# A change to a kernel

A Trainium2 kernel in Tile for eight cores. Each change is traced through the code before it is run; then its result is given, and at the end why.

## The inputs

From the reference program:

~~~python
kernel_name = 'mk_xattn_ffn_d1_seqx_r4_293de5'
~~~

The reference program's inputs, by name, type and shape, before any split over the cores:

~~~text
x: bfloat16 [2, 512, 512]
ctx_2048: bfloat16 [2, 1024, 512]
L0_xattn_Wq: bfloat16 [512, 512]
L0_xattn_bq: bfloat16 [512]
L0_xattn_Wkv: bfloat16 [512, 1024]
L0_xattn_bkv: bfloat16 [1024]
L0_xattn_Wp: bfloat16 [512, 512]
L0_xattn_bp: bfloat16 [512]
L0_ffn_Wg: bfloat16 [8, 512, 512]
L0_ffn_Wu: bfloat16 [8, 512, 512]
L0_ffn_Wd: bfloat16 [8, 512, 512]
L0_ffn_Wr: bfloat16 [512, 8]
L0_ffn_temperature: bfloat16 [1]
~~~

## The kernel

This version passes the check below.

~~~python
import numpy as np
import concourse.bass as bass
import concourse.tile as tile
from concourse import mybir
F32 = mybir.dt.float32
F16 = mybir.dt.float16
BF = mybir.dt.bfloat16
ACT = mybir.ActivationFunctionType
OP = mybir.AluOpType
AX = mybir.AxisListType
RG = [list(range(8))]
H, HD, D = 16, 32, 512
MAGIC = 12582912.0
LN255 = float(np.log(255.0))
QSCALE = float(1.0 / np.sqrt(np.float32(HD)))
CENTER = float(1.0 / np.e)
LOWER = float(np.float32(0.5 - np.log(4.0 / 3.0)))
UPPER = 0.5
L255H = float(np.float16(LN255))
L255L = LN255 - L255H
def input_shard_spec():
    return {
        "L0_ffn_Wg": ("hbm", None, None),
        "L0_ffn_Wu": ("hbm", None, None),
        "L0_ffn_Wd": ("hbm", None, None),
    }
def kernel(tc, ins, outs):
    nc = tc.nc
    V, G, A, T, S = nc.vector, nc.gpsimd, nc.scalar, nc.tensor, nc.sync
    x = ins["x"][:].flatten_outer_dims()
    ctx = ins["ctx_2048"][:].flatten_outer_dims()
    out = outs[0][:].flatten_outer_dims()
    E = mybir.EngineType
    from contextlib import ExitStack
    with ExitStack() as es:
        sb = es.enter_context(tc.sbuf_pool(name="sb", bufs=1))
        wk = es.enter_context(tc.sbuf_pool(name="wk", bufs=2))
        eb = es.enter_context(tc.sbuf_pool(name="eb", bufs=3))
        pa = es.enter_context(tc.psum_pool(name="pa", bufs=2))
        pb = es.enter_context(tc.psum_pool(name="pb", bufs=3))
        pv = es.enter_context(tc.psum_pool(name="pv", bufs=1))
        es.enter_context(tc.manual_schedule(engines={E.PE, E.DVE, E.Activation, E.SP}))
        ctx_sb = [wk.tile([128, 4, D], BF, name="ctx", bufs=3) for c in range(3)]
        def load_ctx(eng, c, t0, t1):
            eng.dma_start(out=ctx_sb[c][:, t0:t1],
                          in_=ctx[c * 512 + t0 * 128:c * 512 + t1 * 128].rearrange("(t p) f -> p t f", p=128))
        load_ctx(A, 0, 0, 2)
        bq_sb = sb.tile([1, D], BF, name="bq_sb")
        A.dma_start(out=bq_sb[:], in_=ins["L0_xattn_bq"][:].unsqueeze(0))
        pid = nc.sync.partition_id()
        x_sb = sb.tile([128, D], BF, name="x_sb")
        S.dma_start(out=x_sb[:], in_=x[bass.ds(pid * 128, 128), :])
        wq_sb = sb.tile([128, 4, D], BF, name="wq_sb")
        S.dma_start(out=wq_sb[:], in_=ins["L0_xattn_Wq"][:].rearrange("(k p) f -> p k f", p=128))
        wkv = ins["L0_xattn_Wkv"][:].rearrange("(k p) f -> p k f", p=128)
        wkv_sb = sb.tile([128, 4, 2, 64], BF, name="wkv_sb")
        bkv_sb = sb.tile([1, 2, 64], BF, name="bkv_sb")
        for a in range(2):
            S.dma_start(out=wkv_sb[:, :, a], in_=wkv[:, :, bass.ds(a * D + pid * 64, 64)])
        load_ctx(S, 0, 2, 4)
        for a in range(2):
            S.dma_start(out=bkv_sb[:, a], in_=ins["L0_xattn_bkv"][:].unsqueeze(0)[:, bass.ds(a * D + pid * 64, 64)])
        for c in range(1, 4):
            if c == 3:
                ctx_sb.append(wk.tile([128, 4, D], BF, name="ctx", bufs=3))
            load_ctx(S, c, 0, 4)
        bp_sb = sb.tile([1, D], BF, name="bp_sb")
        S.dma_start(out=bp_sb[:], in_=ins["L0_xattn_bp"][:].unsqueeze(0))
        tmp_sb = sb.tile([128, 1], BF, name="tmp_sb")
        S.dma_start(out=tmp_sb[:], in_=ins["L0_ffn_temperature"][:].unsqueeze(0).to_broadcast([128, 1]))
        wr_sb = sb.tile([128, 4, 8], BF, name="wr_sb")
        S.dma_start(out=wr_sb[:], in_=ins["L0_ffn_Wr"][:].rearrange("(k p) f -> p k f", p=128))
        half_tab = nc.inline_tensor(np.array([[r % 2] for r in range(8)], np.float32), name="half_tab")
        eh = sb.tile([128, 1], F32, name="eh")
        S.dma_start(out=eh[:], in_=half_tab[:][bass.ds(pid, 1), :].to_broadcast([128, 1]))
        dm = sb.tile([128, D], F16, name="dm")
        V.memset(dm[:], 0.0)
        id16 = sb.tile([128, 128], F16, name="id16")
        idb = sb.tile([128, 128], BF, name="idb")
        id32 = sb.tile([128, 128], F32, name="id32")
        for t in (idb, id16, id32):
            V.memset(t[:], 0.0)
            G.affine_select(out=t[:], in_=t[:], pattern=[[-1, 128]], compare_op=OP.not_equal, fill=1.0,
                            base=0, channel_multiplier=1)
        onesb = sb.tile([1, 128], BF, name="onesb")
        V.memset(onesb[:], 1.0)
        mhalf = sb.tile([128, 1], F32, name="mhalf")
        V.memset(mhalf[:], -0.5)
        qaug = sb.tile([128, 8, 2, 64], F16, name="qaug")
        G.memset(qaug[:], 0.0)
        kaug = sb.tile([128, 16, 2, 64], F16, name="kaug")
        nmz = [sb.tile([128, 2, 64], F16, name=f"nmz{t}") for t in range(2)]
        G.memset(kaug[:, :, :, 32:64], 0.0)
        G.memset(kaug[:, :, :, 32:34], 1.0)
        G.memset(kaug[:, :, :, 34:35], L255H)
        G.memset(kaug[:, :, :, 35:36], L255L)
        for t in range(2):
            G.memset(nmz[t][:], 0.0)
            G.memset(nmz[t][:, :, 34:36], 1.0)
        ltri = sb.tile([128, 8, 8], F32, name="ltri")
        G.memset(ltri[:], 0.0)
        G.affine_select(out=ltri[:], in_=ltri[:], pattern=[[-1, 8], [1, 8]], compare_op=OP.is_ge, fill=1.0,
                        base=0, channel_multiplier=0)
        ones32 = sb.tile([64, 128], F32, name="ones32")
        V.memset(ones32[:], 1.0)
        ones16 = sb.tile([128, 32], F16, name="ones16")
        V.memset(ones16[:], 1.0)
        def warm(n):
            w = pb.tile([128, D], F32, name="warm", tag="pb")
            for _ in range(n):
                T.matmul(w[:], dm[:, 0:128], dm[:], start=True, stop=True)
        def bank(pool, tag, shape, dt=F32, name="ps"):
            return pool.tile(shape, dt, name=name, tag=tag)
        def ln_stats(src, tag):
            st = wk.tile([128, 6], F32, name=f"st{tag}")
            V.bn_stats(out=st[:], in_=src)
            mv = wk.tile([128, 2], F32, name=f"mv{tag}")
            V.bn_aggr(out=mv[:], in_=st[:])
            ve = wk.tile([128, 1], F32, name=f"ve{tag}")
            G.tensor_scalar(out=ve[:], in0=mv[:, 1:2], scalar1=1e-5, scalar2=None, op0=OP.add)
            rs = wk.tile([128, 1], F32, name=f"rs{tag}")
            G.tensor_tensor(out=rs[:], in0=ve[:], in1=mhalf[:], op=OP.pow)
            return mv, rs
        def ln_apply(src, dst, mv, rs):
            V.tensor_scalar(out=dst, in0=src, scalar1=mv[:, 0:1], scalar2=rs[:], op0=OP.subtract, op1=OP.mult)
        def quant_a(ps, shape, pre, tag):
            n = shape[:-1]
            am = wk.tile(n, F32, name=f"am{tag}")
            V.tensor_reduce(out=am[:], in_=ps, axis=AX.X, op=OP.max, apply_absolute_value=True)
            s = wk.tile(n, F32, name=f"qs{tag}")
            V.tensor_scalar(out=s[:], in0=am[:], scalar1=pre / 127.0, scalar2=1e-8, op0=OP.mult, op1=OP.max)
            r = wk.tile(n, F32, name=f"qr{tag}")
            V.reciprocal(out=r[:], in_=s[:])
            if pre != 1.0:
                V.tensor_scalar(out=r[:], in0=r[:], scalar1=pre, scalar2=None, op0=OP.mult)
            ax = len(n)
            tq = wk.tile(shape, F32, name=f"tq{tag}")
            V.tensor_tensor(out=tq[:], in0=ps, in1=r[:].unsqueeze(ax).to_broadcast(shape), op=OP.mult)
            V.tensor_scalar(out=tq[:], in0=tq[:], scalar1=MAGIC, scalar2=MAGIC, op0=OP.add, op1=OP.subtract)
            return tq, s[:].unsqueeze(ax).to_broadcast(shape)
        def quant_b(dst, tq, s):
            V.tensor_tensor(out=dst, in0=tq[:], in1=s, op=OP.mult)
        ctxT, ctps, kvps = {}, {}, {}
        kTf = sb.tile([128, 2048], F16, name="kTf")
        vg = sb.tile([128, 16, 64], F16, name="vg")
        def ctx_transpose(c, t0=0, t1=4):
            if t0 == 0:
                ctps[c] = bank(pa, "pa", [128, 4, 512], BF, "ptc")
            for k in range(4):
                for t in range(t0, t1):
                    T.transpose(ctps[c][:, k, t * 128:(t + 1) * 128], ctx_sb[c][:, t, k * 128:(k + 1) * 128], idb[:])
        def ctx_copy(c, eng, k0, k1):
            if c not in ctxT:
                ctxT[c] = wk.tile([128, 4, 512], BF, name="ctxT")
            eng(out=ctxT[c][:, k0:k1], in_=ctps[c][:, k0:k1])
        def kv_proj(c):
            if c % 2 == 0:
                kvps[c // 2] = bank(pa, "pa", [128, 8, 2, 64], name="kv")
            ps = kvps[c // 2][:, (c % 2) * 4:(c % 2) * 4 + 4]
            T.matmul(ps, onesb[:], bkv_sb[:].unsqueeze(1).to_broadcast([1, 4, 2, 64]), start=True, stop=False,
                     skip_group_check=True)
            for t in range(4):
                for k in range(4):
                    T.matmul(ps[:, t], ctxT[c][:, k, t * 128:(t + 1) * 128], wkv_sb[:, k], start=False,
                             stop=(t == 3 and k == 3), skip_group_check=True)
            A.copy(out=vg[:, c * 4:c * 4 + 4], in_=ps[:, :, 1])
        def k_quant(b):
            t, s_ = quant_a(kvps[b][:, :, 0].rearrange("p t (h d) -> p t h d", d=HD), [128, 8, 2, HD], 1.0, "k")
            quant_b(kaug[:, b * 8:b * 8 + 8, :, 0:HD], t, s_)
        def k_transpose(c):
            p = bank(pb, "pb", [128, 4, 128], F16, "ktp")
            for t in range(4):
                T.transpose(p[:, t], kaug[:, c * 4 + t].rearrange("p h c -> p (h c)"), id16[:])
            A.copy(out=kTf[:, c * 512:(c + 1) * 512], in_=p[:].rearrange("p t f -> p (t f)"))
        warm(8)
        mv1, rs1 = ln_stats(x_sb[:], "1")
        xn = sb.tile([128, D], F16, name="xn")
        ln_apply(x_sb[:], xn[:], mv1, rs1)
        xnT = sb.tile([128, 4, 128], F16, name="xnT")
        ctx_transpose(0, 0, 2)
        warm(3)
        pt = bank(pb, "pb", [128, 4, 128], F16, "ptx")
        for k in range(4):
            T.transpose(pt[:, k], xn[:, k * 128:(k + 1) * 128], id16[:])
        V.tensor_copy(out=xnT[:], in_=pt[:])
        warm(1)
        qp = bank(pb, "pb", [128, D], name="qp")
        T.matmul(qp[:], onesb[:], bq_sb[:], start=True, stop=False)
        for k in range(4):
            T.matmul(qp[:], xnT[:, k], wq_sb[:, k], start=False, stop=(k == 3))
        ctx_transpose(0, 2, 4)
        ctx_copy(0, A.copy, 0, 4)
        tq, sq = quant_a(qp[:].rearrange("p (h d) -> p h d", d=HD), [128, 16, HD], QSCALE, "q")
        quant_b(qaug[:].rearrange("p r h c -> p (r h) c")[:, :, 0:HD], tq, sq)
        ctx_transpose(1)
        ctx_copy(1, A.copy, 0, 2)
        ctx_copy(1, V.tensor_copy, 2, 4)
        kv_proj(0)
        qtp = bank(pb, "pb", [128, 8, 128], F16, "qtp")
        for r in range(8):
            T.transpose(qtp[:, r], qaug[:, r].rearrange("p h c -> p (h c)"), id16[:])
        qts = sb.tile([128, 8, 128], F16, name="qts")
        V.tensor_copy(out=qts[:], in_=qtp[:])
        qTa = sb.tile([128, 8, 128], F16, name="qTa")
        with tc.collective(replica_groups=RG, sems=1, shared_outs=[qTa[:]]) as cc:
            inc = cc.remote_dma_broadcast_einops(qTa[:], qts[:], remote_sem=cc.sems[0], rearrange="R p S f -> S p R f")
            cc.wait_inc(cc.sems[0], inc, acquire=[qTa[:]])
        kv_proj(1)
        ctx_transpose(2)
        ctx_copy(2, A.copy, 0, 2)
        ctx_copy(2, V.tensor_copy, 2, 4)
        k_quant(0)
        ctx_transpose(3)
        ctx_copy(3, A.copy, 0, 4)
        kv_proj(2)
        k_transpose(0)
        k_transpose(1)
        kv_proj(3)
        k_quant(1)
        k_transpose(2)
        k_transpose(3)
        wp_sb = sb.tile([128, 4, D], BF, name="wp_sb")
        G.tensor_copy(out=wp_sb[0:1, 0, 0:1], in_=qTa[0:1, 0, 0:1])
        S.dma_start(out=wp_sb[:], in_=ins["L0_xattn_Wp"][:].rearrange("(r p) f -> p r f", p=128))
        xr = []
        for s in range(2):
            t = sb.tile([128, D], BF, name=f"xr{s}")
            S.dma_start(out=t[:], in_=x[bass.ds(s * 512 + (pid // 2) * 128, 128), :])
            xr.append(t)
        wg_sb = sb.tile([128, 4, 4, D], BF, name="wg_sb")
        wu_sb = sb.tile([128, 4, 4, D], BF, name="wu_sb")
        wd_sb = sb.tile([128, 4, 4, D], BF, name="wd_sb")
        for e in range(4):
            for t, n in ((wg_sb, "L0_ffn_Wg"), (wu_sb, "L0_ffn_Wu"), (wd_sb, "L0_ffn_Wd")):
                S.dma_start(out=t[:, e], in_=ins[n][e].rearrange("(k p) f -> p k f", p=128))
        ats = [sb.tile([128, 8, 64], F16, name=f"ats{s}") for s in range(2)]
        vq = sb.tile([128, 16, 64], F16, name="vq")
        sv = sb.tile([128, 1], F32, name="sv")
        V.memset(sv[:], 1.0)
        NT = 8
        NC = 4 * NT
        LEAD = 6
        bps = {}
        pas, nms, qtbs, ets, rts, accs, c16s = {}, {}, {}, {}, {}, {}, {}
        def afill(m):
            if m >= NC:
                return
            i, j = divmod(m, 4)
            pas[m] = bank(pa, "pa", [128, 2, 512], name="pA")
            for h in range(2):
                T.matmul(pas[m][:, h], qTa[64 * h:64 * h + 64, i], kTf[64 * h:64 * h + 64, j * 512:j * 512 + 512],
                         start=True, stop=True)
        def red(m):
            if m >= NC:
                return
            i, j = divmod(m, 4)
            if j == 0:
                nms[i] = wk.tile([128, 2, 4], F32, name="nm4", bufs=3)
            V.tensor_reduce(out=nms[i][:, :, j:j + 1], in_=pas.pop(m)[:], axis=AX.X, op=OP.max, negate=True)
        def negmax(i):
            V.tensor_reduce(out=nmz[i % 2][:, :, 32:33], in_=nms[i][:], axis=AX.X, op=OP.min)
        def qtr(i):
            qt = bank(pb, "pb", [128, 128], name="qt")
            T.matmul(qt[:], nmz[i % 2][:].rearrange("p h c -> p (h c)"), id16[:], start=True, stop=False)
            T.matmul(qt[:], id16[:], qTa[:, i], start=False, stop=True)
            qtbs[i] = wk.tile([128, 128], F16, name="qTb")
            A.copy(out=qtbs[i][:], in_=qt[:])
        def bfill(n):
            i, j = divmod(n, 4)
            if j % 2 == 0:
                ets[n // 2] = eb.tile([128, 2, 2, 4, 128], F16, name="e")
            ps = [bank(pb, "pb", [128, 4, 128], name="pB") for h in range(2)]
            for c in range(4):
                for h in range(2):
                    k0 = (j * 4 + c) * 128
                    T.matmul(ps[h][:, c], kTf[64 * h:64 * h + 64, k0:k0 + 128], qtbs[i][64 * h:64 * h + 64, :],
                             start=True, stop=True)
            bps[n] = ps
        def bexp(n):
            for h in range(2):
                A.activation(out=ets[n // 2][:, n % 2, h], in_=bps[n][h][:], func=ACT.Exp)
            bps.pop(n)
        def rnd(u):
            rts[u] = eb.tile([128, 2, 2, 4, 128], F16, name="r")
            V.tensor_scalar(out=rts[u][:], in0=ets[u][:], scalar1=MAGIC, scalar2=MAGIC, op0=OP.add, op1=OP.subtract)
        def pvmm(n):
            if n < 0:
                return
            i, j = divmod(n, 4)
            if j == 0:
                accs[i] = bank(pv, "acc", [128, 128], name="acc")
            acc, e, r = accs[i], ets[n // 2], rts[n // 2]
            for c in range(4):
                kt = j * 4 + c
                for h in range(2):
                    T.matmul(acc[32 * h:32 * h + 32], vq[:, kt, 32 * h:32 * h + 32], r[:, n % 2, h, c],
                             start=(kt == 0), stop=(kt == 15), tile_position=(0, 32 * h), skip_group_check=True)
                    T.matmul(acc[64 + 32 * h:96 + 32 * h], ones16[:], e[:, n % 2, h, c],
                             start=(kt == 0), stop=(kt == 15), tile_position=(0, 64 + 32 * h), skip_group_check=True)
        pvss, acts = {}, {}
        def evac(i):
            pvss[i] = wk.tile([128, 128], F32, name="pvs")
            A.activation(out=pvss[i][:], in_=accs[i][:], func=ACT.Copy, scale=sv[:])
        def fin(i):
            acts[i] = bank(pb, "pb", [128, 128], name="acT")
            T.transpose(acts[i][:], pvss[i][:], id32[:])
        def norm(i):
            acT = acts[i]
            dst = ats[i // 4][:, 2 * (i % 4):2 * (i % 4) + 2]
            rec = wk.tile([128, 2], F32, name="rec")
            V.reciprocal(out=rec[:], in_=acT[:, 64:128:32])
            V.tensor_scalar(out=rec[:], in0=rec[:], scalar1=1e-8, scalar2=None, op0=OP.max)
            V.tensor_tensor(out=dst.rearrange("p e (h c) -> p e h c", c=32),
                            in0=acT[:, 0:64].rearrange("p (h c) -> p h c", c=32).unsqueeze(1).to_broadcast([128, 2, 2, 32]),
                            in1=rec[:].unsqueeze(1).unsqueeze(3).to_broadcast([128, 2, 2, 32]), op=OP.mult)
        v3 = vg[:]
        def quant_v():
            vam = wk.tile([128, 64], F32, name="vam")
            V.tensor_reduce(out=vam[:], in_=v3.rearrange("p k c -> p c k"), axis=AX.X, op=OP.max, apply_absolute_value=True)
            vtp = bank(pb, "pb", [64, 128], name="vtp")
            T.transpose(vtp[:], vam[:], id32[:])
            yield
            vmx = wk.tile([64, 1], F32, name="vmx")
            V.tensor_reduce(out=vmx[:], in_=vtp[:], axis=AX.X, op=OP.max)
            V.tensor_scalar(out=sv[0:64], in0=vmx[:], scalar1=1.0 / 127.0, scalar2=1e-8, op0=OP.mult, op1=OP.max)
            yield
            rsv = wk.tile([64, 1], F32, name="rsv")
            V.reciprocal(out=rsv[:], in_=sv[0:64])
            yield
            dg = wk.tile([64, 64], F32, name="dg")
            V.tensor_scalar(out=dg[:], in0=id32[0:64, 0:64], scalar1=rsv[:], scalar2=None, op0=OP.mult)
            vbp = bank(pb, "pb", [128, 64], name="vbp")
            T.matmul(vbp[:], ones32[:], dg[:], start=True, stop=True)
            yield
            vbs = wk.tile([128, 64], F32, name="vbs")
            V.tensor_copy(out=vbs[:], in_=vbp[:])
            yield
            vt = wk.tile([128, 16, 64], F32, name="vt", bufs=1)
            V.tensor_tensor(out=vt[:], in0=v3, in1=vbs[:].unsqueeze(1).to_broadcast([128, 16, 64]), op=OP.mult)
            yield
            V.tensor_scalar(out=vq[:], in0=vt[:], scalar1=MAGIC, scalar2=MAGIC, op0=OP.add, op1=OP.subtract)
        rtmp = sb.tile([128, 1], F32, name="rtmp")
        V.reciprocal(out=rtmp[:], in_=tmp_sb[:])
        V.tensor_scalar(out=rtmp[:], in0=rtmp[:], scalar1=0.5, scalar2=None, op0=OP.mult)
        ehc = sb.tile([128, 1], F32, name="ehc")
        V.tensor_scalar(out=ehc[:], in0=eh[:], scalar1=-1.0, scalar2=1.0, op0=OP.mult, op1=OP.add)
        def small(n, shape, dt=F32):
            return wk.tile(shape, dt, name=n)
        def router(z):
            t = small("rt", [128, 8])
            A.activation(out=t[:], in_=z, func=ACT.Tanh, scale=rtmp[:])
            inh = small("inh", [128, 8])
            V.tensor_scalar(out=inh[:], in0=t[:], scalar1=0.5, scalar2=0.5, op0=OP.mult, op1=OP.add)
            d = small("dist", [128, 8])
            V.tensor_scalar(out=d[:], in0=inh[:], scalar1=CENTER, scalar2=None, op0=OP.subtract)
            V.scalar_tensor_tensor(out=d[:], in0=d[:], scalar=-1.0, in1=d[:], op0=OP.mult, op1=OP.max)
            w1 = small("w1", [128, 8])
            A.activation(out=w1[:], in_=d[:], func=ACT.Exp, scale=-1.0 / 0.1)
            fb = small("fb", [128, 8])
            A.activation(out=fb[:], in_=d[:], func=ACT.Exp, scale=-1.0 / 0.3)
            mk = small("mk", [128, 8])
            V.tensor_scalar(out=mk[:], in0=inh[:], scalar1=LOWER, scalar2=None, op0=OP.is_ge)
            V.scalar_tensor_tensor(out=mk[:], in0=inh[:], scalar=UPPER, in1=mk[:], op0=OP.is_le, op1=OP.mult)
            V.tensor_tensor(out=w1[:], in0=w1[:], in1=mk[:], op=OP.mult)
            ws = small("ws", [128, 1])
            V.tensor_reduce(out=ws[:], in_=w1[:], axis=AX.X, op=OP.add)
            fj = fb[:].unsqueeze(1).to_broadcast([128, 8, 8])
            fi = fb[:].unsqueeze(2).to_broadcast([128, 8, 8])
            gt = small("gt", [128, 8, 8])
            V.tensor_tensor(out=gt[:], in0=fj, in1=fi, op=OP.is_gt)
            eq = small("eq", [128, 8, 8])
            V.tensor_tensor(out=eq[:], in0=fj, in1=fi, op=OP.is_equal)
            V.tensor_tensor(out=eq[:], in0=eq[:], in1=ltri[:], op=OP.mult)
            V.tensor_tensor(out=gt[:], in0=gt[:], in1=eq[:], op=OP.add)
            rk = small("rk", [128, 8])
            V.tensor_reduce(out=rk[:], in_=gt[:], axis=AX.X, op=OP.add)
            V.scalar_tensor_tensor(out=fb[:], in0=rk[:], scalar=1.5, in1=fb[:], op0=OP.is_lt, op1=OP.mult)
            fs = small("fs", [128, 1])
            V.tensor_reduce(out=fs[:], in_=fb[:], axis=AX.X, op=OP.add)
            V.tensor_scalar(out=fs[:], in0=fs[:], scalar1=1e-8, scalar2=None, op0=OP.max)
            V.reciprocal(out=fs[:], in_=fs[:])
            no = small("no", [128, 1])
            V.tensor_scalar(out=no[:], in0=ws[:], scalar1=1e-8, scalar2=None, op0=OP.is_lt)
            ya = small("ya", [128, 1])
            V.tensor_scalar(out=ya[:], in0=no[:], scalar1=-1.0, scalar2=1.0, op0=OP.mult, op1=OP.add)
            V.tensor_tensor(out=no[:], in0=no[:], in1=fs[:], op=OP.mult)
            V.tensor_scalar(out=fb[:], in0=fb[:], scalar1=no[:], scalar2=None, op0=OP.mult)
            V.scalar_tensor_tensor(out=w1[:], in0=w1[:], scalar=ya[:], in1=fb[:], op0=OP.mult, op1=OP.add)
            V.tensor_reduce(out=ws[:], in_=w1[:], axis=AX.X, op=OP.add)
            V.tensor_scalar(out=ws[:], in0=ws[:], scalar1=1e-8, scalar2=None, op0=OP.max)
            V.reciprocal(out=ws[:], in_=ws[:])
            V.tensor_scalar(out=w1[:], in0=w1[:], scalar1=ws[:], scalar2=None, op0=OP.mult)
            wo = small("wo", [128, 4])
            V.tensor_scalar(out=wo[:], in0=w1[:, 0:4], scalar1=ehc[:], scalar2=0.5, op0=OP.mult, op1=OP.mult)
            w2 = small("w2", [128, 4])
            V.tensor_scalar(out=w2[:], in0=w1[:, 4:8], scalar1=eh[:], scalar2=0.5, op0=OP.mult, op1=OP.mult)
            wf = small("wf", [128, 4], F16)
            V.tensor_tensor(out=wf[:], in0=wo[:], in1=w2[:], op=OP.add)
            return wf
        xTs, wbs, x1s, wfs = {}, {}, {}, {}
        def chain(s):
            atr = wk.tile([128, 8, 64], F16, name="atr")
            with tc.collective(replica_groups=RG, sems=1, shared_outs=[atr[:]]) as cc:
                inc = cc.remote_dma_broadcast_einops(atr[:], ats[s][:], remote_sem=cc.sems[0], rearrange="R p S f -> S p R f")
                cc.wait_inc(cc.sems[0], inc, acquire=[atr[:]])
            yield
            pt = bank(pb, "pb", [128, 4, 128], F16, "pta")
            for k in range(4):
                T.transpose(pt[:, k], atr[:, 2 * k:2 * k + 2].rearrange("p r c -> p (r c)"), id16[:])
            atT = wk.tile([128, 4, 128], F16, name="atT")
            A.copy(out=atT[:], in_=pt[:])
            yield
            yp = bank(pb, "pb", [128, D], name="yp")
            T.matmul(yp[:], onesb[:], bp_sb[:], start=True, stop=False)
            for k in range(4):
                T.matmul(yp[:], atT[:, k], wp_sb[:, k], start=False, stop=(k == 3))
            yield
            x1 = wk.tile([128, D], F32, name="x1")
            V.tensor_tensor(out=x1[:], in0=yp[:], in1=xr[s][:], op=OP.add)
            mv, rs = ln_stats(x1[:], "2")
            x1s[s] = x1
            yield
            xn2 = wk.tile([128, D], F16, name="xn2")
            ln_apply(x1[:], xn2[:], mv, rs)
            yield
            pt = bank(pb, "pb", [128, 4, 128], F16, "pt2")
            for k in range(4):
                T.transpose(pt[:, k], xn2[:, k * 128:(k + 1) * 128], id16[:])
            xT = wk.tile([128, 4, 128], F16, name="xT")
            V.tensor_copy(out=xT[:], in_=pt[:])
            xTs[s] = xT
        def weights(s):
            xT = xTs[s]
            zp = bank(pb, "pb", [128, 8], name="zp")
            for k in range(4):
                T.matmul(zp[:], xT[:, k], wr_sb[:, k], start=(k == 0), stop=(k == 3))
            wfs[s] = router(zp[:])
        def wbc(s):
            wf = wfs[s]
            wbp = bank(pb, "pb", [128, 4, 128], name="wbp")
            for e in range(4):
                T.matmul(wbp[:, e], wf[:, e:e + 1].to_broadcast([128, 128]), id16[:], start=True, stop=True)
            wb = wk.tile([128, 4, 1, 128], BF, name="wb")
            A.copy(out=wb[:, :, 0], in_=wbp[:])
            wbs[s] = wb
        h3s, y2s = {}, {}
        def gu(s, e):
            p = bank(pa, "pa", [128, 2, 4, 128], name="gu")
            for a, w in enumerate((wg_sb, wu_sb)):
                for ft in range(4):
                    for k in range(4):
                        T.matmul(p[:, a, ft], w[:, e, k, ft * 128:(ft + 1) * 128], xTs[s][:, k],
                                 start=(k == 0), stop=(k == 3))
            th = wk.tile([128, 4, 128], BF, name="th")
            A.activation(out=th[:], in_=p[:, 0], func=ACT.Tanh, scale=0.5)
            h1 = wk.tile([128, 4, 128], BF, name="h1")
            V.scalar_tensor_tensor(out=h1[:], in0=th[:], scalar=1.0, in1=p[:, 0], op0=OP.add, op1=OP.mult)
            h2 = wk.tile([128, 4, 128], BF, name="h2", bufs=4)
            V.tensor_tensor(out=h2[:], in0=h1[:], in1=p[:, 1], op=OP.mult)
            h3s[s, e] = h2
        def hw(s, e):
            h3 = wk.tile([128, 4, 128], BF, name="h3", bufs=3)
            V.tensor_tensor(out=h3[:], in0=h3s[s, e][:], in1=wbs[s][:, e].to_broadcast([128, 4, 128]), op=OP.mult)
            h3s[s, e] = h3
        def down(s, e):
            if e == 0:
                y2s[s] = bank(pv, "acc", [128, D], name="y2")
            for ft in range(4):
                T.matmul(y2s[s][:], h3s[s, e][:, ft], wd_sb[:, e, ft], start=(e == 0 and ft == 0), stop=(e == 3 and ft == 3))
        def gather(s):
            part = wk.tile([128, D], BF, name="part")
            V.scalar_tensor_tensor(out=part[:], in0=x1s[s][:], scalar=0.5, in1=y2s[s][:], op0=OP.mult, op1=OP.add)
            allp = wk.tile([128, 8, D], BF, name="allp")
            with tc.collective(replica_groups=RG, sems=1, shared_outs=[allp[:]]) as cc:
                inc = cc.remote_dma_broadcast_einops(allp[:], part[:], remote_sem=cc.sems[0], repeat="R p f -> S p R f")
                cc.wait_inc(cc.sems[0], inc, acquire=[allp[:]])
            return allp
        def store(s, allp):
            fo = wk.tile([128, 4, D], BF, name="fo")
            a4 = allp[:].rearrange("p (g e) f -> p g e f", e=2)
            V.tensor_tensor(out=fo[:], in0=a4[:, :, 0], in1=a4[:, :, 1], op=OP.add)
            S.dma_start(out=out[s * 512:(s + 1) * 512].rearrange("(g p) f -> p g f", p=128), in_=fo[:])
        qv = quant_v()
        for m in range(LEAD + 1):
            afill(m)
            if m < 6:
                warm(2)
            if m >= 1:
                red(m - 1)
            if m >= 2:
                next(qv, None)
            if m == 4:
                negmax(0)
        for _ in qv:
            pass
        qtr(0)
        bfill(0)
        ca = chain(0)
        for n in range(NC):
            i, j = divmod(n, 4)
            m = n + LEAD
            pvmm(n - 3)
            if n >= 8 and j == 0:
                norm(i - 2)
            if n == 20:
                next(ca)
            afill(m + 1)
            bexp(n)
            red(m)
            if m % 4 == 3 and m < NC:
                negmax(m // 4)
            if n % 2 == 0 and n >= 2:
                rnd(n // 2 - 1)
            if n >= 4 and j == 2:
                evac(i - 1)
            if n >= 7 and j == 3:
                fin(i - 1)
            if n + 1 < NC:
                bfill(n + 1)
            if n >= 24:
                next(ca, None)
            if m % 4 == 0 and m <= NC and n > 0:
                qtr(m // 4 - 1)
            if n == 30:
                gu(0, 0)
        rnd(15)
        norm(6)
        for n in range(NC - 3, NC):
            pvmm(n)
        evac(7)
        fin(7)
        norm(7)
        c1 = chain(1)
        next(c1)
        weights(0)
        gu(0, 1)
        wbc(0)
        hw(0, 0)
        hw(0, 1)
        gu(0, 2)
        down(0, 0)
        down(0, 1)
        next(c1, None)
        next(c1, None)
        next(c1, None)
        gu(0, 3)
        hw(0, 2)
        hw(0, 3)
        down(0, 2)
        next(c1, None)
        next(c1, None)
        down(0, 3)
        a0 = gather(0)
        gu(1, 0)
        weights(1)
        gu(1, 1)
        gu(1, 2)
        store(0, a0)
        wbc(1)
        hw(1, 0)
        hw(1, 1)
        down(1, 0)
        down(1, 1)
        gu(1, 3)
        hw(1, 2)
        hw(1, 3)
        down(1, 2)
        down(1, 3)
        store(1, gather(1))
~~~

## The check

Each version is built for the chip and then run in the instruction-level simulator with its race detector on. The run must end, and the outputs must be finite and agree with the reference within bounds. A version can fail by a data race, a semaphore race, a deadlock, NaN or inf, wrong values, a read of memory that it has not written, or a refusal by the build. The simulator fills memory that was never written with NaN and refuses most reads of bytes that still belong to an earlier tile. Tile gives a tile its slot at its first write; tiles of one tag take their slots in the order in which the code first writes them, while other ready work may be reordered; a deadlock over slots is found when the kernel is built. The race detector takes semaphore waits and drains, with what follows from them, as order. Queue order serves between TensorE's matmuls and transposes, except in the row-tile case below; on another engine it does not order a compute instruction's write after an earlier compute instruction's read, whatever the distance. It also counts as data races, when nothing orders them, two engines on one PSUM bank and 32-partition quadrant, reads included; two matmuls from different row tiles of one tiling mode into one bank and quadrant; and two Pool instructions in which different Q7 cores both read or both write the same 16 partitions, the cores being counted from each operand's start partition. A wait on an engine's compute instruction covers its earlier compute instructions. Most reads of SBUF or PSUM bytes last written under another tensor's name are refused, padding included.

## Change 1, to the kernel above

~~~diff
--- before.py
+++ after.py
@@ -69,10 +69,18 @@
         tmp_sb = sb.tile([128, 1], BF, name="tmp_sb")
         S.dma_start(out=tmp_sb[:], in_=ins["L0_ffn_temperature"][:].unsqueeze(0).to_broadcast([128, 1]))
         wr_sb = sb.tile([128, 4, 8], BF, name="wr_sb")
-        S.dma_start(out=wr_sb[:], in_=ins["L0_ffn_Wr"][:].rearrange("(k p) f -> p k f", p=128))
-        half_tab = nc.inline_tensor(np.array([[r % 2] for r in range(8)], np.float32), name="half_tab")
-        eh = sb.tile([128, 1], F32, name="eh")
-        S.dma_start(out=eh[:], in_=half_tab[:][bass.ds(pid, 1), :].to_broadcast([128, 1]))
+        wrv = ins["L0_ffn_Wr"][:].rearrange("(k p) f -> p k f", p=128)
+        S.dma_start(out=wr_sb[:, :, 0:4], in_=wrv[:, :, bass.ds((pid % 2) * 4, 4)])
+        S.dma_start(out=wr_sb[:, :, 4:8], in_=wrv[:, :, bass.ds(4 - (pid % 2) * 4, 4)])
+        tab = np.zeros((8, 8, 8), np.float32)
+        for c in range(8):
+            g = [(a + 4 * (c % 2)) % 8 for a in range(8)]
+            for a in range(8):
+                for b in range(8):
+                    tab[c, a, b] = float(g[b] < g[a])
+        order_tab = nc.inline_tensor(tab.reshape(8, 64), name="order_tab")
+        ltri = sb.tile([128, 8, 8], F32, name="ltri")
+        S.dma_start(out=ltri[:].rearrange("p i j -> p (i j)"), in_=order_tab[:][bass.ds(pid, 1), :].to_broadcast([128, 64]))
         dm = sb.tile([128, D], F16, name="dm")
         V.memset(dm[:], 0.0)
         id16 = sb.tile([128, 128], F16, name="id16")
@@ -97,10 +105,8 @@
         for t in range(2):
             G.memset(nmz[t][:], 0.0)
             G.memset(nmz[t][:, :, 34:36], 1.0)
-        ltri = sb.tile([128, 8, 8], F32, name="ltri")
-        G.memset(ltri[:], 0.0)
-        G.affine_select(out=ltri[:], in_=ltri[:], pattern=[[-1, 8], [1, 8]], compare_op=OP.is_ge, fill=1.0,
-                        base=0, channel_multiplier=0)
+        dbias = sb.tile([128, 1], F32, name="dbias")
+        G.memset(dbias[:], 0.5 - CENTER)
         ones32 = sb.tile([64, 128], F32, name="ones32")
         V.memset(ones32[:], 1.0)
         ones16 = sb.tile([128, 32], F16, name="ones16")
@@ -127,16 +133,22 @@
             n = shape[:-1]
             am = wk.tile(n, F32, name=f"am{tag}")
             V.tensor_reduce(out=am[:], in_=ps, axis=AX.X, op=OP.max, apply_absolute_value=True)
+            yield
             s = wk.tile(n, F32, name=f"qs{tag}")
             V.tensor_scalar(out=s[:], in0=am[:], scalar1=pre / 127.0, scalar2=1e-8, op0=OP.mult, op1=OP.max)
+            yield
             r = wk.tile(n, F32, name=f"qr{tag}")
             V.reciprocal(out=r[:], in_=s[:])
+            yield
             if pre != 1.0:
                 V.tensor_scalar(out=r[:], in0=r[:], scalar1=pre, scalar2=None, op0=OP.mult)
+                yield
             ax = len(n)
             tq = wk.tile(shape, F32, name=f"tq{tag}")
             V.tensor_tensor(out=tq[:], in0=ps, in1=r[:].unsqueeze(ax).to_broadcast(shape), op=OP.mult)
+            yield
             V.tensor_scalar(out=tq[:], in0=tq[:], scalar1=MAGIC, scalar2=MAGIC, op0=OP.add, op1=OP.subtract)
+            yield
             return tq, s[:].unsqueeze(ax).to_broadcast(shape)
         def quant_b(dst, tq, s):
             V.tensor_tensor(out=dst, in0=tq[:], in1=s, op=OP.mult)
@@ -154,19 +166,27 @@
                 ctxT[c] = wk.tile([128, 4, 512], BF, name="ctxT")
             eng(out=ctxT[c][:, k0:k1], in_=ctps[c][:, k0:k1])
         def kv_proj(c):
-            if c % 2 == 0:
-                kvps[c // 2] = bank(pa, "pa", [128, 8, 2, 64], name="kv")
-            ps = kvps[c // 2][:, (c % 2) * 4:(c % 2) * 4 + 4]
-            T.matmul(ps, onesb[:], bkv_sb[:].unsqueeze(1).to_broadcast([1, 4, 2, 64]), start=True, stop=False,
+            kvps[c] = bank(pb, "pb", [128, 4, 2, 64], name="kv")
+            ps = kvps[c]
+            T.matmul(ps[:], onesb[:], bkv_sb[:].unsqueeze(1).to_broadcast([1, 4, 2, 64]), start=True, stop=False,
                      skip_group_check=True)
             for t in range(4):
                 for k in range(4):
                     T.matmul(ps[:, t], ctxT[c][:, k, t * 128:(t + 1) * 128], wkv_sb[:, k], start=False,
                              stop=(t == 3 and k == 3), skip_group_check=True)
             A.copy(out=vg[:, c * 4:c * 4 + 4], in_=ps[:, :, 1])
-        def k_quant(b):
-            t, s_ = quant_a(kvps[b][:, :, 0].rearrange("p t (h d) -> p t h d", d=HD), [128, 8, 2, HD], 1.0, "k")
-            quant_b(kaug[:, b * 8:b * 8 + 8, :, 0:HD], t, s_)
+        def k_quant(c):
+            t, s_ = yield from quant_a(kvps[c][:, :, 0].rearrange("p t (h d) -> p t h d", d=HD), [128, 4, 2, HD], 1.0, "k")
+            quant_b(kaug[:, c * 4:c * 4 + 4, :, 0:HD], t, s_)
+        def q_quant():
+            tq, sq = yield from quant_a(qp[:].rearrange("p (h d) -> p h d", d=HD), [128, 16, HD], QSCALE, "q")
+            quant_b(qaug[:].rearrange("p r h c -> p (r h) c")[:, :, 0:HD], tq, sq)
+        def run(*gens):
+            gens = list(gens)
+            while gens:
+                for g in list(gens):
+                    if next(g, 0) == 0:
+                        gens.remove(g)
         def k_transpose(c):
             p = bank(pb, "pb", [128, 4, 128], F16, "ktp")
             for t in range(4):
@@ -190,11 +210,9 @@
             T.matmul(qp[:], xnT[:, k], wq_sb[:, k], start=False, stop=(k == 3))
         ctx_transpose(0, 2, 4)
         ctx_copy(0, A.copy, 0, 4)
-        tq, sq = quant_a(qp[:].rearrange("p (h d) -> p h d", d=HD), [128, 16, HD], QSCALE, "q")
-        quant_b(qaug[:].rearrange("p r h c -> p (r h) c")[:, :, 0:HD], tq, sq)
+        run(q_quant())
         ctx_transpose(1)
-        ctx_copy(1, A.copy, 0, 2)
-        ctx_copy(1, V.tensor_copy, 2, 4)
+        ctx_copy(1, A.copy, 0, 4)
         kv_proj(0)
         qtp = bank(pb, "pb", [128, 8, 128], F16, "qtp")
         for r in range(8):
@@ -205,20 +223,18 @@
         with tc.collective(replica_groups=RG, sems=1, shared_outs=[qTa[:]]) as cc:
             inc = cc.remote_dma_broadcast_einops(qTa[:], qts[:], remote_sem=cc.sems[0], rearrange="R p S f -> S p R f")
             cc.wait_inc(cc.sems[0], inc, acquire=[qTa[:]])
+        ctx_transpose(2)
         kv_proj(1)
-        ctx_transpose(2)
         ctx_copy(2, A.copy, 0, 2)
+        run(k_quant(0))
         ctx_copy(2, V.tensor_copy, 2, 4)
-        k_quant(0)
         ctx_transpose(3)
+        k_transpose(0)
+        kv_proj(2)
         ctx_copy(3, A.copy, 0, 4)
-        kv_proj(2)
-        k_transpose(0)
+        run(k_quant(1))
         k_transpose(1)
         kv_proj(3)
-        k_quant(1)
-        k_transpose(2)
-        k_transpose(3)
         wp_sb = sb.tile([128, 4, D], BF, name="wp_sb")
         G.tensor_copy(out=wp_sb[0:1, 0, 0:1], in_=qTa[0:1, 0, 0:1])
         S.dma_start(out=wp_sb[:], in_=ins["L0_xattn_Wp"][:].rearrange("(r p) f -> p r f", p=128))
@@ -257,6 +273,16 @@
             if j == 0:
                 nms[i] = wk.tile([128, 2, 4], F32, name="nm4", bufs=3)
             V.tensor_reduce(out=nms[i][:, :, j:j + 1], in_=pas.pop(m)[:], axis=AX.X, op=OP.max, negate=True)
+        def red_copy(m):
+            c16s[m] = wk.tile([128, 2, 512], F16, name="c16")
+            A.copy(out=c16s[m][:], in_=pas.pop(m)[:])
+        def red16(m):
+            i, j = divmod(m, 4)
+            c = c16s.pop(m)
+            for h in range(2):
+                jk = wk.tile([128, 512], F16, name="junk")
+                V.tensor_scalar(out=jk[:], in0=c[:, h], scalar1=-1.0, scalar2=None, op0=OP.mult, op1=OP.min,
+                                accum_out=nms[i][:, h, j:j + 1])
         def negmax(i):
             V.tensor_reduce(out=nmz[i % 2][:, :, 32:33], in_=nms[i][:], axis=AX.X, op=OP.min)
         def qtr(i):
@@ -342,62 +368,64 @@
         rtmp = sb.tile([128, 1], F32, name="rtmp")
         V.reciprocal(out=rtmp[:], in_=tmp_sb[:])
         V.tensor_scalar(out=rtmp[:], in0=rtmp[:], scalar1=0.5, scalar2=None, op0=OP.mult)
-        ehc = sb.tile([128, 1], F32, name="ehc")
-        V.tensor_scalar(out=ehc[:], in0=eh[:], scalar1=-1.0, scalar2=1.0, op0=OP.mult, op1=OP.add)
         def small(n, shape, dt=F32):
             return wk.tile(shape, dt, name=n)
-        def router(z):
+        wfs = {}
+        def router(s, z):
             t = small("rt", [128, 8])
             A.activation(out=t[:], in_=z, func=ACT.Tanh, scale=rtmp[:])
+            d = small("dist", [128, 8])
+            A.activation(out=d[:], in_=t[:], func=ACT.Abs, scale=0.5, bias=dbias[:])
+            fb = small("fb", [128, 8])
+            A.activation(out=fb[:], in_=d[:], func=ACT.Exp, scale=-1.0 / 0.3)
+            w1 = small("w1", [128, 8])
+            A.activation(out=w1[:], in_=d[:], func=ACT.Exp, scale=-1.0 / 0.1)
             inh = small("inh", [128, 8])
             V.tensor_scalar(out=inh[:], in0=t[:], scalar1=0.5, scalar2=0.5, op0=OP.mult, op1=OP.add)
-            d = small("dist", [128, 8])
-            V.tensor_scalar(out=d[:], in0=inh[:], scalar1=CENTER, scalar2=None, op0=OP.subtract)
-            V.scalar_tensor_tensor(out=d[:], in0=d[:], scalar=-1.0, in1=d[:], op0=OP.mult, op1=OP.max)
-            w1 = small("w1", [128, 8])
-            A.activation(out=w1[:], in_=d[:], func=ACT.Exp, scale=-1.0 / 0.1)
-            fb = small("fb", [128, 8])
-            A.activation(out=fb[:], in_=d[:], func=ACT.Exp, scale=-1.0 / 0.3)
+            yield
             mk = small("mk", [128, 8])
             V.tensor_scalar(out=mk[:], in0=inh[:], scalar1=LOWER, scalar2=None, op0=OP.is_ge)
+            yield
             V.scalar_tensor_tensor(out=mk[:], in0=inh[:], scalar=UPPER, in1=mk[:], op0=OP.is_le, op1=OP.mult)
-            V.tensor_tensor(out=w1[:], in0=w1[:], in1=mk[:], op=OP.mult)
-            ws = small("ws", [128, 1])
-            V.tensor_reduce(out=ws[:], in_=w1[:], axis=AX.X, op=OP.add)
+            yield
             fj = fb[:].unsqueeze(1).to_broadcast([128, 8, 8])
             fi = fb[:].unsqueeze(2).to_broadcast([128, 8, 8])
+            eq = small("eq", [128, 8, 8])
+            V.tensor_tensor(out=eq[:], in0=fj, in1=fi, op=OP.is_equal)
+            yield
             gt = small("gt", [128, 8, 8])
             V.tensor_tensor(out=gt[:], in0=fj, in1=fi, op=OP.is_gt)
-            eq = small("eq", [128, 8, 8])
-            V.tensor_tensor(out=eq[:], in0=fj, in1=fi, op=OP.is_equal)
+            yield
             V.tensor_tensor(out=eq[:], in0=eq[:], in1=ltri[:], op=OP.mult)
+            yield
+            ws = small("ws", [128, 1])
+            V.scalar_tensor_tensor(out=w1[:], in0=w1[:], scalar=1.0, in1=mk[:], op0=OP.mult, op1=OP.mult, accum_out=ws[:])
+            yield
             V.tensor_tensor(out=gt[:], in0=gt[:], in1=eq[:], op=OP.add)
+            yield
+            no = small("no", [128, 1])
+            V.tensor_scalar(out=no[:], in0=ws[:], scalar1=1e-8, scalar2=None, op0=OP.is_lt)
+            yield
             rk = small("rk", [128, 8])
             V.tensor_reduce(out=rk[:], in_=gt[:], axis=AX.X, op=OP.add)
+            yield
+            ya = small("ya", [128, 1])
+            V.tensor_scalar(out=ya[:], in0=ws[:], scalar1=1e-8, scalar2=None, op0=OP.is_ge)
+            yield
             V.scalar_tensor_tensor(out=fb[:], in0=rk[:], scalar=1.5, in1=fb[:], op0=OP.is_lt, op1=OP.mult)
-            fs = small("fs", [128, 1])
-            V.tensor_reduce(out=fs[:], in_=fb[:], axis=AX.X, op=OP.add)
-            V.tensor_scalar(out=fs[:], in0=fs[:], scalar1=1e-8, scalar2=None, op0=OP.max)
-            V.reciprocal(out=fs[:], in_=fs[:])
-            no = small("no", [128, 1])
-            V.tensor_scalar(out=no[:], in0=ws[:], scalar1=1e-8, scalar2=None, op0=OP.is_lt)
-            ya = small("ya", [128, 1])
-            V.tensor_scalar(out=ya[:], in0=no[:], scalar1=-1.0, scalar2=1.0, op0=OP.mult, op1=OP.add)
-            V.tensor_tensor(out=no[:], in0=no[:], in1=fs[:], op=OP.mult)
+            yield
             V.tensor_scalar(out=fb[:], in0=fb[:], scalar1=no[:], scalar2=None, op0=OP.mult)
-            V.scalar_tensor_tensor(out=w1[:], in0=w1[:], scalar=ya[:], in1=fb[:], op0=OP.mult, op1=OP.add)
-            V.tensor_reduce(out=ws[:], in_=w1[:], axis=AX.X, op=OP.add)
+            yield
+            V.scalar_tensor_tensor(out=w1[:], in0=w1[:], scalar=ya[:], in1=fb[:], op0=OP.mult, op1=OP.add, accum_out=ws[:])
+            yield
             V.tensor_scalar(out=ws[:], in0=ws[:], scalar1=1e-8, scalar2=None, op0=OP.max)
+            yield
             V.reciprocal(out=ws[:], in_=ws[:])
-            V.tensor_scalar(out=w1[:], in0=w1[:], scalar1=ws[:], scalar2=None, op0=OP.mult)
-            wo = small("wo", [128, 4])
-            V.tensor_scalar(out=wo[:], in0=w1[:, 0:4], scalar1=ehc[:], scalar2=0.5, op0=OP.mult, op1=OP.mult)
-            w2 = small("w2", [128, 4])
-            V.tensor_scalar(out=w2[:], in0=w1[:, 4:8], scalar1=eh[:], scalar2=0.5, op0=OP.mult, op1=OP.mult)
+            yield
             wf = small("wf", [128, 4], F16)
-            V.tensor_tensor(out=wf[:], in0=wo[:], in1=w2[:], op=OP.add)
-            return wf
-        xTs, wbs, x1s, wfs = {}, {}, {}, {}
+            V.tensor_scalar(out=wf[:], in0=w1[:, 0:4], scalar1=ws[:], scalar2=0.5, op0=OP.mult, op1=OP.mult)
+            wfs[s] = wf
+        xTs, wbs, x1s = {}, {}, {}
         def chain(s):
             atr = wk.tile([128, 8, 64], F16, name="atr")
             with tc.collective(replica_groups=RG, sems=1, shared_outs=[atr[:]]) as cc:
@@ -430,11 +458,10 @@
             V.tensor_copy(out=xT[:], in_=pt[:])
             xTs[s] = xT
         def weights(s):
-            xT = xTs[s]
             zp = bank(pb, "pb", [128, 8], name="zp")
             for k in range(4):
-                T.matmul(zp[:], xT[:, k], wr_sb[:, k], start=(k == 0), stop=(k == 3))
-            wfs[s] = router(zp[:])
+                T.matmul(zp[:], xTs[s][:, k], wr_sb[:, k], start=(k == 0), stop=(k == 3))
+            return router(s, zp[:])
         def wbc(s):
             wf = wfs[s]
             wbp = bank(pb, "pb", [128, 4, 128], name="wbp")
@@ -444,13 +471,18 @@
             A.copy(out=wb[:, :, 0], in_=wbp[:])
             wbs[s] = wb
         h3s, y2s = {}, {}
-        def gu(s, e):
-            p = bank(pa, "pa", [128, 2, 4, 128], name="gu")
-            for a, w in enumerate((wg_sb, wu_sb)):
-                for ft in range(4):
-                    for k in range(4):
-                        T.matmul(p[:, a, ft], w[:, e, k, ft * 128:(ft + 1) * 128], xTs[s][:, k],
-                                 start=(k == 0), stop=(k == 3))
+        gus = {}
+        def gum(s, e, f0, f1):
+            if f0 == 0:
+                gus[s, e] = bank(pa, "pa", [128, 2, 4, 128], name="gu")
+            for f in range(f0, f1):
+                a, ft = divmod(f, 4)
+                w = (wg_sb, wu_sb)[a]
+                for k in range(4):
+                    T.matmul(gus[s, e][:, a, ft], w[:, e, k, ft * 128:(ft + 1) * 128], xTs[s][:, k],
+                             start=(k == 0), stop=(k == 3))
+        def gua(s, e):
+            p = gus.pop((s, e))
             th = wk.tile([128, 4, 128], BF, name="th")
             A.activation(out=th[:], in_=p[:, 0], func=ACT.Tanh, scale=0.5)
             h1 = wk.tile([128, 4, 128], BF, name="h1")
@@ -462,108 +494,161 @@
             h3 = wk.tile([128, 4, 128], BF, name="h3", bufs=3)
             V.tensor_tensor(out=h3[:], in0=h3s[s, e][:], in1=wbs[s][:, e].to_broadcast([128, 4, 128]), op=OP.mult)
             h3s[s, e] = h3
-        def down(s, e):
-            if e == 0:
-                y2s[s] = bank(pv, "acc", [128, D], name="y2")
-            for ft in range(4):
-                T.matmul(y2s[s][:], h3s[s, e][:, ft], wd_sb[:, e, ft], start=(e == 0 and ft == 0), stop=(e == 3 and ft == 3))
+        def down(s, e, cols=(0, 1)):
+            if e == 0 and 0 in cols:
+                y2s[s, 0] = bank(pv, "acc", [128, 256], name="y2a")
+            if e == 0 and 1 in cols:
+                y2s[s, 1] = bank(pb, "pb", [128, 256], name="y2b")
+            for c in cols:
+                for ft in range(4):
+                    T.matmul(y2s[s, c][:], h3s[s, e][:, ft], wd_sb[:, e, ft, c * 256:(c + 1) * 256],
+                             start=(e == 0 and ft == 0), stop=(e == 3 and ft == 3))
         def gather(s):
-            part = wk.tile([128, D], BF, name="part")
-            V.scalar_tensor_tensor(out=part[:], in0=x1s[s][:], scalar=0.5, in1=y2s[s][:], op0=OP.mult, op1=OP.add)
-            allp = wk.tile([128, 8, D], BF, name="allp")
-            with tc.collective(replica_groups=RG, sems=1, shared_outs=[allp[:]]) as cc:
-                inc = cc.remote_dma_broadcast_einops(allp[:], part[:], remote_sem=cc.sems[0], repeat="R p f -> S p R f")
-                cc.wait_inc(cc.sems[0], inc, acquire=[allp[:]])
+            part = wk.tile([128, 2, 256], BF, name="part")
+            allp = wk.tile([128, 2, 8, 256], BF, name="allp")
+            with tc.collective(replica_groups=RG, sems=2, shared_outs=[allp[:]]) as cc:
+                for c in range(2):
+                    V.scalar_tensor_tensor(out=part[:, c], in0=x1s[s][:, c * 256:(c + 1) * 256], scalar=0.5,
+                                           in1=y2s[s, c][:], op0=OP.mult, op1=OP.add)
+                    inc = cc.remote_dma_broadcast_einops(allp[:, c], part[:, c], remote_sem=cc.sems[c],
+                                                         repeat="R p f -> S p R f")
+                    cc.wait_inc(cc.sems[c], inc, acquire=[allp[:, c]])
             return allp
         def store(s, allp):
-            fo = wk.tile([128, 4, D], BF, name="fo")
-            a4 = allp[:].rearrange("p (g e) f -> p g e f", e=2)
-            V.tensor_tensor(out=fo[:], in0=a4[:, :, 0], in1=a4[:, :, 1], op=OP.add)
-            S.dma_start(out=out[s * 512:(s + 1) * 512].rearrange("(g p) f -> p g f", p=128), in_=fo[:])
+            for c in range(2):
+                fo = wk.tile([128, 4, 256], BF, name="fo")
+                a4 = allp[:, c].rearrange("p (g e) f -> p g e f", e=2)
+                V.tensor_tensor(out=fo[:], in0=a4[:, :, 0], in1=a4[:, :, 1], op=OP.add)
+                S.dma_start(out=out[s * 512:(s + 1) * 512, c * 256:(c + 1) * 256].rearrange("(g p) f -> p g f", p=128),
+                            in_=fo[:])
         qv = quant_v()
-        for m in range(LEAD + 1):
-            afill(m)
-            if m < 6:
-                warm(2)
-            if m >= 1:
-                red(m - 1)
-            if m >= 2:
-                next(qv, None)
-            if m == 4:
-                negmax(0)
+        afill(0)
+        afill(1)
+        run(k_quant(2))
+        k_transpose(2)
+        red(0)
+        afill(2)
+        run(k_quant(3))
+        k_transpose(3)
+        red(1)
+        afill(3)
+        next(qv)
+        red(2)
+        afill(4)
+        next(qv)
+        red(3)
+        next(qv)
+        negmax(0)
+        qtr(0)
+        afill(5)
+        bfill(0)
+        next(qv)
+        red(4)
+        next(qv)
+        red_copy(5)
+        afill(6)
         for _ in qv:
             pass
-        qtr(0)
-        bfill(0)
+        red16(5)
         ca = chain(0)
+        rt = iter(())
         for n in range(NC):
             i, j = divmod(n, 4)
             m = n + LEAD
+            helped = m % 4 == 1 and m < NC
             pvmm(n - 3)
             if n >= 8 and j == 0:
                 norm(i - 2)
             if n == 20:
                 next(ca)
+            if helped:
+                red_copy(m)
             afill(m + 1)
             bexp(n)
-            red(m)
+            if not helped:
+                red(m)
             if m % 4 == 3 and m < NC:
                 negmax(m // 4)
             if n % 2 == 0 and n >= 2:
                 rnd(n // 2 - 1)
+            if helped:
+                red16(m)
             if n >= 4 and j == 2:
                 evac(i - 1)
             if n >= 7 and j == 3:
                 fin(i - 1)
             if n + 1 < NC:
                 bfill(n + 1)
-            if n >= 24:
+            if n >= 22:
                 next(ca, None)
+            if n == 27:
+                rt = weights(0)
+            if n >= 27:
+                for _ in range(4):
+                    next(rt, None)
+            if n >= 28:
+                gum(0, 0, 2 * (n - 28), 2 * (n - 28) + 2)
             if m % 4 == 0 and m <= NC and n > 0:
                 qtr(m // 4 - 1)
-            if n == 30:
-                gu(0, 0)
+        gua(0, 0)
+        for _ in rt:
+            pass
+        pvmm(29)
         rnd(15)
-        norm(6)
-        for n in range(NC - 3, NC):
-            pvmm(n)
+        wbc(0)
+        pvmm(30)
+        pvmm(31)
+        gum(0, 1, 0, 4)
         evac(7)
+        hw(0, 0)
         fin(7)
         norm(7)
         c1 = chain(1)
         next(c1)
-        weights(0)
-        gu(0, 1)
-        wbc(0)
-        hw(0, 0)
+        gum(0, 1, 4, 8)
+        down(0, 0)
+        gua(0, 1)
         hw(0, 1)
-        gu(0, 2)
-        down(0, 0)
+        next(c1)
+        gum(0, 2, 0, 4)
+        next(c1)
+        gum(0, 2, 4, 8)
+        next(c1)
+        gua(0, 2)
+        hw(0, 2)
         down(0, 1)
+        next(c1)
+        gum(0, 3, 0, 4)
         next(c1, None)
-        next(c1, None)
-        next(c1, None)
-        gu(0, 3)
-        hw(0, 2)
+        gum(0, 3, 4, 8)
+        rt = weights(1)
+        next(rt)
+        gua(0, 3)
         hw(0, 3)
         down(0, 2)
-        next(c1, None)
-        next(c1, None)
+        gum(1, 0, 0, 8)
         down(0, 3)
         a0 = gather(0)
-        gu(1, 0)
-        weights(1)
-        gu(1, 1)
-        gu(1, 2)
-        store(0, a0)
+        for _ in range(6):
+            next(rt, None)
+        gum(1, 1, 0, 8)
+        gua(1, 0)
+        for _ in rt:
+            pass
+        gum(1, 2, 0, 8)
         wbc(1)
+        gua(1, 1)
         hw(1, 0)
         hw(1, 1)
         down(1, 0)
+        gum(1, 3, 0, 8)
         down(1, 1)
-        gu(1, 3)
+        gua(1, 2)
         hw(1, 2)
+        gua(1, 3)
         hw(1, 3)
+        store(0, a0)
         down(1, 2)
-        down(1, 3)
+        down(1, 3, (0,))
+        down(1, 3, (1,))
         store(1, gather(1))
~~~

### Trace

1. Hunks in order.
- Inputs: `wr_sb` is filled by two DMAs with column starts `(pid % 2) * 4` and `4 - (pid % 2) * 4`; `ltri` comes from `order_tab`; `eh`, `ehc` and `half_tab` go.
- `dbias` [128,1] is added with a Pool memset.
- `quant_a` becomes a generator; `k_quant` works per chunk c; `run` drives it.
- `kv_proj` moves its PSUM tile from tag "pa" to one tag "pb" tile per chunk.
- The prologue order of ctx, kv, k_quant and k_transpose changes.
- `red_copy`/`red16`: new `c16` and `junk` tiles, accumulating into `nms`.
- `router` becomes a generator with `accum_out`; `weights` returns it.
- `gu` splits into `gum`/`gua`; `down`, `gather` and `store` split into column halves, with `y2b` on "pb" and two semaphores.
- Main loop: chain(0) resumes at n=22, `weights(0)` runs at n=27, `gum(0,0)` from n=28; the tail is reordered.

2. Router permutation. On an odd core, local column a is expert (a+4)%8, and `g` is exactly that list. The old `ltri` filled 1 where -i+j >= 0 fails, which is j<i; the new entry is `float(g[b] < g[a])`, the same tie rule over true indices. The own half is always columns 0:4, so `wf` from `w1[:, 0:4]` equals the old blend by `eh`/`ehc`. Column starts are 0 or 4 with width 4 of 8, in bounds. Closed.

3. Router arithmetic. d = |0.5t + 0.5 - CENTER| = |inh - CENTER|. Dropping `fs` is harmless, since `w1` is renormalised by `ws` and a fallback row has fb of at least exp(-0.64/0.3), about 0.12. `ya` by `is_ge` complements `is_lt`. The two `accum_out` forms must yield a sum; the Trainium skill does not state which ALU op `scalar_tensor_tensor` reduces with, so that is left open.

4. `red16`. Is the maximum changed by the F16 copy? Rounding is monotone, and `nmz` is F16 anyway, so the rounded maximum is the same. `nms[i]` is created by `red` at j=0, and the helped trip has j=1, so the tile exists; m=5 follows red(4). Closed.

5. Generators. `next(g, 0) == 0` is false for a yielded None and true at the end, so `run` ends. `router` has 16 yields; trips 27..31 give 20 calls, so `wfs[0]` exists before `wbc(0)`. chain(0): first call at n=20, then n=22 pta, 23 yp, 24 x1, 25 xn2, 26 xT. `xTs[0]` exists at n=27. Closed.

6. PSUM space. "pa" is 2 x 4 KiB = 4 banks, "pb" 3 banks, "pv" 1 bank: all 8. The half-width y2 tiles fit a bank each. The pools are not altered, so "pb" has three slots for everything it now holds.

7. "pb" in the prologue. kv0, qtp and kv1 are live together; kv1 takes qp's slot after `run(q_quant())`. ktp0 and kv2 take the slots of qtp, free after its `qts` copy, and kv0, free after `run(k_quant(0))` and the `vg` copy; ktp1 takes ktp0's after its ACT copy; kv3 takes kv1's. Then kv2 and kv3 are live, and ktp2 takes ktp1's after k_quant(2). "pa": pA0 and pA1 follow ctps2 and ctps3, whose copies were issued earlier. qt, pB(0) x 2, and vbp after qt's copy: three at most. Closed.

8. "pb" in a middle trip, n=23 (i=5, j=3). `fin(4)` takes one slot, `bfill(24)` two, then chain's yp asks for a fourth. Who frees one? `norm(4)` on DVE at n=24, or `bexp(24)` on ACT at n=24. Ahead of norm(4) on DVE are red16(29) and earlier work; ahead of bexp(24) on ACT are red_copy(29) and bexp(23). None of these reads yp, and yp's reader `V.tensor_tensor(out=x1[:], in0=yp[:], ...)` is issued at the n=24 chain step, after norm(4). PE waits a little and goes on. Closed by that position.

9. n=26: pB(27) x 2 plus pt2, freed by the same step's `V.tensor_copy(out=xT[:], ...)`; then qtr(7) takes that slot and frees it by the `qtbs` copy. Closed.

10. n=27 (i=6, j=3), where `zp` is new. `bexp(27)` frees pB(27). Then `fin(i - 1)` is fin(5): `acts[5]` takes a slot, whose only reader is norm(5), issued at n=28. Then `bfill(n + 1)` is bfill(28): two pB tiles, whose only readers are bexp(28), issued at n=28. All three slots are held. Then `rt = weights(0)` issues `T.matmul(zp[:], ...)`: a fourth tile. Does a release lie free of it, as in step 8?

11. After `weights(0)`, the same trip calls `next(rt, None)` four times. The first emits on ACT `A.activation(out=t[:], in_=z, func=ACT.Tanh, ...)`, then Abs and two Exps, and on DVE `V.tensor_scalar(out=inh[:], in0=t[:], ...)`. All of these are before any n=28 instruction. The kernel fixes code order on PE, DVE and Activation by `tc.manual_schedule(engines={E.PE, E.DVE, E.Activation, E.SP})`.
- acT(5): freed by norm(5) on DVE, behind `inh`, which needs `t`, which needs the Tanh, which needs zp.
- pB(28): freed by bexp(28) on ACT, behind the Tanh, which needs zp.
- zp needs one of those three slots.
The cycle is complete on both engines. The PSUM skill page's strict FIFO for ScalarE and VectorE means the queues cannot step around it either.

12. Could an older slot still be available? qt(7) and pt2 of n=26 must already be released to make room for acT and the pB pair in n=27; with three slots, acT plus two pB use the pool completely. kv tiles are long gone, and `y2b` is only written later, by `down(0, 0)`. No fourth slot exists. The difference from step 8 is that yp's reader came after the releasers, while zp's reader comes before both.

13. Remaining places. `gum(0,0)` at n=28 takes a "pa" slot after pA31 was the last fill at n=24; free. `gather` writes the two halves of `allp` under separate semaphores `cc.sems[c]`, and `store` reads each half after its acquire; no fault is seen. In the tail, `y2b` holds one "pb" slot while pta, yp, pt2 and zp pass through the other two; this would matter only after step 11.

14. Weighing. The permutation, the F16 maximum and the generators close; the reduction op of `accum_out` stays open but lies behind the slot cycle. The cycle at n=27 depends only on the three "pb" slots and fixed engine orders, so it holds on every schedule and should be found when the kernel is built: a deadlock over the slot for `zp`.

Verdict before the run: it deadlocks (chance of passing: 4 in 100).

### Result

The version deadlocked.

~~~text
concourse.bass_interp.DeadlockException: Deadlock detected!
Tile zp_1613 (needed by I-1614, InstMatmult from kernel.py::463) is waiting for a slot of tag 'pb' of pool 'pb' (bufs=3); all of that tag's slots are held by acT_1600, pB_1603, pB_1604.
If the tiles on a line above must be live at the same time, raise bufs= for their tag or give some of them another tag.
Core 0, ins I-1615, InstMatmult from kernel.py::463 deadlocked waiting for instruction I-1614, InstMatmult from kernel.py::463 to start in instruction I-1615
Core 0, ins I-1616, InstMatmult from kernel.py::463 deadlocked waiting for instruction I-1615, InstMatmult from kernel.py::463 to start in instruction I-1616
Core 0, ins I-1619, InstActivation from kernel.py::376 deadlocked waiting for instruction I-1617, InstMatmult from kernel.py::463 to complete in instruction I-1619
Core 0, ins I-1621, InstActivation from kernel.py::378 deadlocked waiting for instruction I-1619, InstActivation from kernel.py::376 to complete in instruction I-1621
Core 0, ins I-1623, InstActivation from kernel.py::380 deadlocked waiting for instruction I-1621, InstActivation from kernel.py::378 to complete in instruction I-1623
Core 0, ins I-1625, InstActivation from kernel.py::382 deadlocked waiting for instruction I-1621, InstActivation from kernel.py::378 to complete in instruction I-1625
Core 0, ins I-1625, InstActivation from kernel.py::382 deadlocked waiting for instruction I-1623, InstActivation from kernel.py::380 to start in instruction I-1625
Core 0, ins I-1627, InstTensorScalarPtr from kernel.py::384 deadlocked waiting for instruction I-1619, InstActivation from kernel.py::376 to complete in instruction I-1627
Core 0, ins I-1629, InstTensorScalarPtr from kernel.py::387 deadlocked wait
~~~

## Trying a fix

Steps 10 and 11 found it: `zp_1613` lacks a slot beside `acT_1600`, `pB_1603` and `pB_1604`; line 463 is its matmul, line 376 the Tanh. The message is cut. The start must follow `norm(5)`. The change also dropped `norm(6)`, leaving `ats[1][:, 4:6]` unwritten; restore it.

~~~diff
--- before.py
+++ after.py
@@ -582,7 +582,7 @@
             if n >= 22:
                 next(ca, None)
-            if n == 27:
+            if n == 28:
                 rt = weights(0)
-            if n >= 27:
+            if n >= 28:
                 for _ in range(4):
                     next(rt, None)
@@ -596,4 +596,5 @@
         pvmm(29)
         rnd(15)
+        norm(6)
         wbc(0)
         pvmm(30)
~~~

At n=28 `norm(5)` and `bexp(28)` precede the router, so `bfill(29)` and `zp` fill exactly three slots. The 16 calls left in the loop plus the drain finish `wfs[0]` before `wbc(0)`. Later, `y2b` leaves two "pb" slots, enough for each tile in turn. `norm(6)` completes `ats[1]`. The risk is in what the deadlock hid: the reduction behind `accum_out`, the half-width gather and its two semaphores. Chance of passing: 77 in 100.

The patched version passed the check.

The run passed, so the deadlock is gone and nothing behind it fails the check; the patched version was not run on a chip. The patch cures the fault, giving up one trip of router overlap. "The start must follow `norm(5)`" is too strong: `weights(0)` and its first `next` could also stand before `fin(5)` at n=27, where the Tanh frees zp. No run tested `norm(6)` alone.

## Why change 1 failed

The deciding rule is in the check: a tile waits for a slot of its tag. `tc.manual_schedule` adds the fixed order, so the release must not be queued behind a reader of the waiting tile. Before the change, `weights(0)` ran after the loop, behind every `bexp` and `norm`. For the second fault the rule is that most reads of bytes never written fail the check; the old tail's `norm(6)` wrote them before `chain(1)` sent them.

On a chip. The build stops while the instructions are being ordered, so no program exists and nothing reaches a chip.

The trace in hindsight. Steps 10 to 12 decided it, and they hold. There is an omission: step 1 sums up the tail as "the tail is reordered", and no later step notices that `norm(6)` is gone, although `fin(6)` at n=31 still writes its tile. Step 14 therefore ranks the slot cycle alone, and this second fault went unnamed. Step 3 left the reduction of `accum_out` open; the patched version keeps those lines and passes, so the simulator's values agree with the reference within bounds.

To carry over. When a PSUM tile is added to a fixed-order pipeline, list the tag's live tiles at that point and, where they hold every slot, check that a release of one comes, on its engine, before anything that waits on the new tile. When a loop tail is rewritten, tick off every per-index call, such as norm(0) to norm(7).
